# A change to a kernel

A Trainium2 kernel in raw Bass. Each change is traced through the code before it is run; then its result is given, and at the end why.

## The inputs

The reference program's inputs, by name, type and shape:

~~~text
x: float32 [50000, 256]
src: int32 [50000]
dst: int32 [50000]
edge_type_2: int32 [50000]
L0_gnn_W_rel: float32 [2, 256, 256]
L0_gnn_b_rel: float32 [2, 256]
L0_gnn_W_ih: float32 [1024, 256]
L0_gnn_b_ih: float32 [1024]
L0_gnn_b_hh: float32 [1024]
L0_gnn_W1: float32 [128, 256]
L0_gnn_b1: float32 [128]
L0_gnn_W2: float32 [128, 128]
L0_gnn_b2: float32 [128]
L0_gnn_W3: float32 [256, 128]
L0_gnn_b3: float32 [256]
~~~

## The kernel

This version passes the check below. Parts that the changes do not touch are left out, as marked.

~~~python
import concourse.bass as bass
from concourse import mybir
from contextlib import ExitStack
F32 = mybir.dt.float32
F16 = mybir.dt.float16
I32 = mybir.dt.int32
ALU = mybir.AluOpType
ACT = mybir.ActivationFunctionType
P = 128
D = 256
KH = D // P
NODES = 50000
EDGES = 50000
NUM_REL = 2
LN_EPS = 1e-5
BLOCKS = 4
ROWS = 125
COLS = EDGES // BLOCKS // ROWS
PAIR = 2 * P
BLOCK_PAIRS = (ROWS * COLS + 2 * (PAIR - 1)) // PAIR
BLOCK_TILES = 2 * BLOCK_PAIRS
BLOCK_SLOTS = BLOCK_PAIRS * PAIR
PAIRS = BLOCKS * BLOCK_PAIRS
TILES = 2 * PAIRS
PARTS = 3
SRC_LOW, DST_LOW = 5, 10
DST_HIGH = NODES.bit_length() - DST_LOW
assert max(NODES.bit_length() - SRC_LOW, SRC_LOW + DST_HIGH, DST_LOW) <= 11
BATCH = 10
BATCHES = COLS // BATCH
SPARE = 65536.0
FAR = 1.0e6
AGG_ROWS = -(-(NODES + PAIR) // P) * P
AGG_PART = AGG_ROWS // P * D
ZERO_REPS = 48
ZERO_W = AGG_PART // ZERO_REPS
assert ZERO_W * ZERO_REPS == AGG_PART
ZERO_DMAS = 6
UNIT = 512
UT = UNIT // P
UNITS = -(-NODES // UNIT)
CHUNKS = 6
WEIGHT_LOADS = 14
CHUNK_ROWS = [0, 512, 768, 128, 640, 896]
RH = D // 2
AGG_SCALE = 2.0 ** -6
class At:
    def __init__(self, j, u, unroll):
        self.j, self.u, self.unroll = j, u, unroll
    def __add__(self, off):
        return At(self.j, self.u + off, self.unroll)
    def __sub__(self, off):
        return At(self.j, self.u - off, self.unroll)
    @property
    def n(self):
        return self.j * self.unroll + self.u
    def slot(self, ring):
        assert self.unroll % ring == 0
        return self.u % ring
    def turn(self, ring):
        return self.j * (self.unroll // ring) + self.u // ring
    def within(self, count):
        return not isinstance(self.j, int) or 0 <= self.n < count
def wait_from(eng, sem, value):
    if not isinstance(value, int) or value > 0:
        eng.wait_ge(sem, value)
def run_steps(eng, first, loop_from, loop_to, last, unroll, step):
    for n in range(first, loop_from):
        step(At(0, n, unroll))
    with eng.Fori(loop_from // unroll, loop_to // unroll) as j:
        for u in range(unroll):
            step(At(j, u, unroll))
    for n in range(loop_to, last):
        step(At(0, n, unroll))
def build(nc, x, src, dst, rel, w_rel, b_rel, w_ih, b_ih, b_hh, w1, b1, w2, b2, w3, b3, out):
    ctx = ExitStack()
    with ctx:
        ctx.enter_context(nc.allow_non_contiguous_dma(reason="bias columns, once"))
        def sb(name, shape, dt=F32):
            return ctx.enter_context(nc.sbuf_tensor(name, shape, dt))
        def sem(name):
            return ctx.enter_context(nc.semaphore(name))
        bank = [ctx.enter_context(nc.psum_tensor(f"bank{i}", [P, 512], F32)) for i in range(8)]
        agg = nc.dram_tensor("agg", (AGG_ROWS, D), F32).ap()
        dst_rows = nc.dram_tensor("dst_rows", (TILES, P), F32).ap()
# ... lines 86 to 97 left out
        REL_W = KH * 2 * D
# ... lines 99 to 108 left out
        b1_col = sb("b1_col", [P, 1])
        b2_col = sb("b2_col", [P, 1])
# ... lines 111 to 129 left out
        before = sb("before", [P, 4, 2])
# ... lines 131 to 134 left out
        def tmp(name, shape, dt=F32):
            return prep_ctx.enter_context(nc.sbuf_tensor(name, shape, dt))
        upper = tmp("upper", [P, P])
        zeros = tmp("zeros", [P, ZERO_W])
# ... lines 139 to 150 left out
        parts_i = tmp("parts_i", [ROWS, PARTS, BLOCKS * COLS], I32)
        mixed_i = tmp("mixed_i", [ROWS, 2, BLOCKS * COLS], I32)
        dst_1 = tmp("dst_1", [ROWS, BLOCKS * COLS], I32)
        parts16 = tmp("parts16", [ROWS, PARTS, BLOCKS * COLS], F16)
        iota16 = tmp("iota16", [ROWS, P, BATCH], F16)
        hot_lane = tmp("hot_lane", [ROWS, 2, P, BATCH], F16)
        hot_is = tmp("hot_is", [ROWS, 2, BLOCK_TILES, BATCH], F16)
        hot_tile = tmp("hot_tile", [ROWS, 2, PARTS, BLOCK_TILES, BATCH], F16)
# ... lines 159 to 185 left out
        x1 = sb("x1", [P, UNIT])
        x1_hi = sb("x1_hi", [P, UNIT], F16)
        x1_lo = sb("x1_lo", [P, UNIT], F16)
        x2 = sb("x2", [P, UNIT])
        x2_hi = sb("x2_hi", [P, UNIT], F16)
        x2_lo = sb("x2_lo", [P, UNIT], F16)
        y = sb("y", [P, 2, UT, D])
        edges_in = sem("edges_in")
        weights_in = sem("weights_in")
        consts = sem("consts")
        zero_tile = sem("zero_tile")
        agg_zeroed = sem("agg_zeroed")
# ... lines 198 to 201 left out
        hot_is_ready = sem("hot_is_ready")
        iota_ready = sem("iota_ready")
        hot_ready = sem("hot_ready")
        hot_last_ready = sem("hot_last_ready")
        hot_used = sem("hot_used")
# ... lines 207 to 245 left out
        sum_done = sem("sum_done")
        summed_ready = sem("summed_ready")
        agg_loaded = [sem(f"agg_loaded{i}") for i in range(2)]
        x_added = [sem(f"x_added{i}") for i in range(2)]
        stored = [sem(f"stored{i}") for i in range(2)]
        row_hi_ready = sem("row_hi_ready")
        row_ready = sem("row_ready")
        row_hi_cleared = sem("row_hi_cleared")
# ... lines 254 to 263 left out
        x1_done = sem("x1_done")
        x1_f_ready = sem("x1_f_ready")
        x1_hi_ready = sem("x1_hi_ready")
        x1_ready = sem("x1_ready")
        x2_done = sem("x2_done")
        x2_f_ready = sem("x2_f_ready")
# ... lines 270 to 290 left out
        GROUPS = weight_groups()
        W_BANK = [bank[4 + g % 4] for g in range(len(GROUPS))]
        def part_view(b, lo, hi, k):
            v = b[:, lo:hi]
            return v.rearrange("p (k o) -> p k o", k=k) if k > 1 else v
        B_T, B_H, B_M, B_G = (bank[0:2], bank[2:4], bank[4:6], bank[6:8])
        N_C, N_X, N_Y = (bank[2:5], bank[5], bank[6:8])
        EDGE_RUN = dict(loop_from=8, loop_to=PAIRS - 8, unroll=4)
        NODE_RUN = dict(loop_from=4, loop_to=UNITS - 4, unroll=2)
        def unit_rows(u):
            return min(u * UNIT, NODES - UNIT) if isinstance(u, int) else u * UNIT
        def unit_view(t, u):
            return t[bass.ds(unit_rows(u), UNIT), :].rearrange("(p t) d -> p t d", t=UT)
        block = ctx.enter_context(nc.Block())
        @block.sync
        def _(sp):
            for i, t in enumerate((src, dst, rel)):
                sp.dma_start(edge_i[:, i, :, :], t.rearrange("(b p c) -> p b c", b=BLOCKS, c=COLS)).then_inc(edges_in, 16)
            for r in range(NUM_REL):
                sp.dma_start(rel_nat[:, r, :, :], w_rel[r, :, :].rearrange("(c p) i -> p c i", p=P)).then_inc(weights_in, 16)
            for c in range(CHUNKS // KH):
                row = CHUNK_ROWS[c]
                sp.dma_start(ih_nat[:, c::CHUNKS // KH, :],
                             w_ih[row:row + D, :].rearrange("(h p) i -> p h i", p=P)).then_inc(weights_in, 16)
            sp.dma_start(w1_nat[:, :], w1).then_inc(weights_in, 16)
            sp.dma_start(w2_nat[:, :], w2).then_inc(weights_in, 16)
            sp.dma_start(w3_nat[:, :, :], w3.rearrange("(c p) i -> p c i", p=P)).then_inc(weights_in, 16)
            sp.wait_ge(src_slots_ready, 1)
            def step(at):
                k = at + 6
                if k.within(PAIRS):
                    wait_from(sp, gathered[k.slot(4)], k.turn(4) * 32)
                    sp.dma_start(src_ring[:, k.slot(4), :],
                                 src_slot[:, bass.ds(k.n * 2, 2)]).then_inc(src_loaded[k.slot(4)], 16)
                k = at
                if isinstance(k.n, int) and k.n == 0:
                    sp.wait_ge(dst_row_ready, 1)
                    sp.dma_start(dst_rows.rearrange("(b t) p -> t b p", b=BLOCKS),
                                 dst_row_sb[:, :, :]).then_inc(dst_rows_stored, 16)
                    sp.wait_ge(dst_rows_stored, 16)
                if k.within(PAIRS):
                    wait_from(sp, same_ready, k.n - 3)
                    sp.dma_start(dst_ring[:, k.slot(4), :],
                                 dst_rows[bass.ds(k.n * 2, 2), :].rearrange("t p -> (t p)").partition_broadcast(P)
                                 ).then_inc(dst_loaded[k.slot(4)], 16)
            run_steps(sp, -6, last=PAIRS, step=step, **EDGE_RUN)
            sp.wait_ge(scattered, 32 * PAIRS)
            def node_step(at):
                k = at + 1
                if k.within(UNITS):
                    sp.wait_ge(row_hi_ready, k.n + 1)
                    sp.sem_inc(row_hi_cleared, 1)
                    wait_from(sp, chunk_done, (k.n - 1) * CHUNKS)
                    sp.sem_inc(row_hi_cleared, 1)
                    sp.dma_start_transpose(a_hi[:, k.slot(2), :, :, :].rearrange("p t h n -> p (t h) n"),
                                           row_hi[:, k.slot(2), :, :].rearrange("p t d -> p (t d)")
                                           ).then_inc(a_hi_turned[k.slot(2)], 16)
                    sp.wait_ge(row_ready, k.n + 1)
                    sp.sem_inc(row_cleared, 1)
                    sp.dma_start_transpose(a_lo[:, k.slot(2), :, :, :].rearrange("p t h n -> p (t h) n"),
                                           row_lo[:, k.slot(2), :, :].rearrange("p t d -> p (t d)")
                                           ).then_inc(a_lo_turned[k.slot(2)], 16)
                k = at + 3
                if k.within(UNITS):
                    wait_from(sp, row_ready, k.n - 1)
                    sp.dma_start(agg_in[:, k.slot(2), :, :], unit_view(agg, k.n)).then_inc(agg_loaded[k.slot(2)], 16)
                k = at - 3
                if k.within(UNITS):
                    sp.wait_ge(x_added[k.slot(2)], 16 * (k.turn(2) + 1))
                    if isinstance(k.n, int) and k.n == UNITS - 1:
                        sp.wait_ge(stored[(k - 1).slot(2)], 16 * ((k - 1).turn(2) + 1))
                    sp.dma_start(unit_view(out, k.n), y[:, k.slot(2), :, :]).then_inc(stored[k.slot(2)], 16)
            run_steps(sp, -3, last=UNITS + 3, step=node_step, **NODE_RUN)
            for s in range(2):
                sp.wait_ge(stored[s], 16 * len(range(s, UNITS, 2)))
        @block.gpsimd
        def _(pool):
            nc.gpsimd.iota(iotaf[:, :], [[1, P]], base=0, channel_multiplier=0,
                           allow_small_or_imprecise_dtypes=True)
            nc.gpsimd.iota(part_id[:, :], [[1, 1]], base=0, channel_multiplier=1,
                           allow_small_or_imprecise_dtypes=True)
            nc.gpsimd.iota(spare_row[:, :], [[P, 2]], base=NODES, channel_multiplier=1,
                           allow_small_or_imprecise_dtypes=True)
            nc.gpsimd.iota(pair_start[:, :, :], [[0, BLOCKS], [PAIR, BLOCK_PAIRS]], base=0, channel_multiplier=0,
                           allow_small_or_imprecise_dtypes=True)
            nc.gpsimd.memset(ones[:, :], 1.0)
            nc.gpsimd.memset(ones16[:, :], 1.0)
            nc.gpsimd.memset(eps[:, :], LN_EPS).then_inc(consts, 1)
            def times_last_part(n, q):
                pool.wait_ge(hot_is_ready, n + 1)
                wait_from(pool, hot_used, n - 1)
                nc.gpsimd.tensor_tensor(hot_tile[:, q, PARTS - 1, :, :], hot_is[:, q, :, :],
                                        parts16[:, PARTS - 1, bass.ds(n * BATCH, BATCH)].unsqueeze(1).to_broadcast(
                                            [ROWS, BLOCK_TILES, BATCH]), ALU.mult).then_inc(hot_last_ready, 1)
            times_last_part(0, 0)
            times_last_part(1, 1)
            with pool.Fori(1, BLOCKS * BATCHES // 2) as g:
                for q in range(2):
                    times_last_part(g * 2 + q, q)
            def step(at):
                k = at - 4
                if k.within(PAIRS):
                    pool.wait_ge(idx_ready, k.n + 1)
                    pool.wait_ge(summed_ready, k.n + 1)
                    if isinstance(k.n, int) and k.n == 0:
                        pool.wait_ge(agg_zeroed, 16 * ZERO_DMAS)
                    wait_from(pool, scattered, k.n * 32)
                    pool.sem_inc(scatters_cleared, 1)
                    for t in range(2):
                        nc.gpsimd.indirect_dma_start(
                            out=agg[:, :],
                            out_offset=bass.IndirectOffsetOnAxis(ap=scatter_idx[:, k.slot(4), t:t + 1], axis=0),
                            in_=summed[:, k.slot(2), t, :], in_offset=None, compute_op=ALU.add).then_inc(scattered, 16)
                k = at + 4
                if k.within(PAIRS):
                    pool.wait_ge(src_loaded[k.slot(4)], 16 * (k.turn(4) + 1))
                    wait_from(pool, normed, k.n - 3)
                    pool.sem_inc(gathers_cleared, 1)
                    for t in range(2):
                        nc.gpsimd.indirect_dma_start(
                            out=xg[:, k.slot(4), t, :], out_offset=None, in_=x[:, :],
                            in_offset=bass.IndirectOffsetOnAxis(ap=src_ring[:, k.slot(4), t:t + 1], axis=0)
                        ).then_inc(gathered[k.slot(4)], 16)
            run_steps(pool, -4, last=PAIRS + 4, step=step, **EDGE_RUN)
            def node_step(at):
                k = at - 2
                if k.within(UNITS):
                    pool.wait_ge(y_ready, k.n + 1)
                    nc.gpsimd.dma_start(out=y[:, k.slot(2), :, :], in_=unit_view(x, k.n),
                                        accum_op=ALU.add).then_inc(x_added[k.slot(2)], 16)
            run_steps(pool, 2, last=UNITS + 2, step=node_step, **NODE_RUN)
        @block.scalar
        def _(act):
            act.dma_start(brel_row[:, :], b_rel.rearrange("r d -> (r d)").partition_broadcast(2)).then_inc(weights_in, 16)
            act.dma_start(bih_col[:, :], b_ih.rearrange("(c p) -> p c", p=P)).then_inc(weights_in, 16)
            act.dma_start(bhh_col[:, :], b_hh.rearrange("(c p) -> p c", p=P)).then_inc(weights_in, 16)
            act.dma_start(b1_col[:, :], b1.rearrange("(p c) -> p c", c=1)).then_inc(weights_in, 16)
            act.dma_start(b2_col[:, :], b2.rearrange("(p c) -> p c", c=1)).then_inc(weights_in, 16)
            act.dma_start(b3_all[:, :], b3.partition_broadcast(P)).then_inc(weights_in, 16)
            act.wait_ge(zero_tile, 1)
            act.wait_ge(edges_in, 48)
            act.wait_ge(weights_in, 16 * WEIGHT_LOADS)
            agg_z = agg.rearrange("(p r) d -> p (r d)", p=P).rearrange("p (n w) -> p n w", w=ZERO_W)
            per = ZERO_REPS // ZERO_DMAS
            for i in range(ZERO_DMAS):
                act.dma_start(agg_z[:, i * per:(i + 1) * per, :],
                              zeros[:, :].unsqueeze(1).to_broadcast([P, per, ZERO_W])).then_inc(agg_zeroed, 16)
            act.wait_ge(consts, 1)
            nc.scalar.copy(iota16[:, :, :], iotaf[0:ROWS, :].unsqueeze(2).to_broadcast([ROWS, P, BATCH])).then_inc(iota_ready, 1)
            for g, (_, targets) in enumerate(GROUPS):
                act.wait_ge(w_turned, g + 1)
                for lo, hi, to_hi, _, k in targets:
                    last = nc.scalar.copy(to_hi, part_view(W_BANK[g], lo, hi, k))
                last.then_inc(w_hi, 1)
            for b in range(BLOCKS):
                act.wait_ge(block_placed, b + 1)
                nc.scalar.copy(placed[:, :, b * BLOCK_TILES:(b + 1) * BLOCK_TILES],
                               bank[b][:, 0:PARTS * BLOCK_TILES].rearrange("p (n t) -> p n t", n=PARTS)).then_inc(block_out, 1)
            def step(at):
                k = at - 4
                if k.within(PAIRS):
                    act.wait_ge(sum_done, k.n + 1)
                    wait_from(act, scattered, (k.n - 1) * 32)
                    nc.scalar.copy(summed[:, k.slot(2), :, :].rearrange("p t d -> p (t d)"),
                                   B_G[k.slot(2)][:, :]).then_inc(summed_ready, 1)
                k = at
                if k.within(PAIRS):
                    act.wait_ge(s_turned, k.n + 1)
                    nc.scalar.activation(s_hi[:, k.slot(2), :], B_T[k.slot(2)][:, :], ACT.Relu).then_inc(s_hi_ready, 1)
                k = at - 3
                if k.within(PAIRS):
                    act.wait_ge(same_before_ready, k.n + 1)
                    nc.scalar.activation(count_tmp[:, k.slot(2), 0, :], same_before[:, k.slot(2), 0, :], ACT.Copy,
                                         accum_out=before[:, k.slot(4), 0:1])
                    nc.scalar.activation(count_tmp[:, k.slot(2), 1:3, :], same_before[:, k.slot(2), 1:3, :], ACT.Copy,
                                         accum_out=before[:, k.slot(4), 1:2]).then_inc(before_ready, 1)
                k = at + 2
                if k.within(PAIRS):
                    act.wait_ge(var_ready, k.n + 1)
                    nc.scalar.activation(std[:, k.slot(2), :], mean_var[:, k.slot(4), :, 1], ACT.Sqrt,
                                         bias=eps[:, 0:1]).then_inc(std_ready, 1)
                k = at - 1
                if k.within(PAIRS):
                    act.wait_ge(h_done, k.n + 1)
                    nc.scalar.activation(h_hi[:, k.slot(2), :], B_H[k.slot(2)][:, :], ACT.Relu).then_inc(h_hi_ready, 1)
                k = at + 1
                if k.within(PAIRS):
                    act.wait_ge(shift_ready, k.n + 1)
                    for t in range(2):
                        last = nc.scalar.activation(xn[:, k.slot(2), t, :], xg[:, k.slot(4), t, :], ACT.Identity,
                                                    bias=shift[:, k.slot(2), t:t + 1], scale=rstd[:, k.slot(2), t:t + 1])
                    last.then_inc(normed, 1)
                k = at - 2
                if k.within(PAIRS):
                    act.wait_ge(m_done, k.n + 1)
                    nc.scalar.activation(m_hi[:, k.slot(2), :], B_M[k.slot(2)][:, :], ACT.Relu).then_inc(m_hi_ready, 1)
            run_steps(act, -2, last=PAIRS + 4, step=step, **EDGE_RUN)
            def gate(k, c):
                half = c // 3
                to, fn = ((g_i, ACT.Sigmoid), (g_g, ACT.Tanh), (g_o, ACT.Sigmoid))[c % 3]
                act.wait_ge(chunk_done, k.n * CHUNKS + c + 1)
                col = CHUNK_ROWS[c] // P
                nc.scalar.activation(to[:, half, :], N_C[c % 3][:, :], fn,
                                     bias=gate_b[:, col:col + 1], scale=1.0 / AGG_SCALE).then_inc(gate_ready, 1)
            def tanh_cell(k, half):
                act.wait_ge(cell_ready, k.n * KH + half + 1)
                nc.scalar.activation(tcell[:, half, :], cell[:, half, :], ACT.Tanh).then_inc(tcell_ready, 1)
            def node_step(at):
                k = at + 1
                if k.within(UNITS):
                    act.wait_ge(agg_loaded[k.slot(2)], 16 * (k.turn(2) + 1))
                    wait_from(act, a_hi_turned[k.slot(2)], 16 * k.turn(2))
                    nc.scalar.mul(row_hi[:, k.slot(2), :, :], agg_in[:, k.slot(2), :, :], AGG_SCALE).then_inc(row_hi_ready, 1)
                if at.within(UNITS):
                    for c in range(3):
                        gate(at, c)
                    tanh_cell(at, 0)
                k = at - 1
                if k.within(UNITS):
                    act.wait_ge(x1_done, k.n + 1)
                    nc.scalar.activation(x1[:, :], N_X[:, :], ACT.Relu, bias=b1_col[:, 0:1]).then_inc(x1_f_ready, 1)
                if at.within(UNITS):
                    gate(at, 3)
                if at.within(UNITS):
                    gate(at, 4)
                k = at - 1
                if k.within(UNITS):
                    act.wait_ge(x2_done, k.n + 1)
                    nc.scalar.activation(x2[:, :], N_X[:, :], ACT.Relu, bias=b2_col[:, 0:1]).then_inc(x2_f_ready, 1)
                if at.within(UNITS):
                    gate(at, 5)
                    tanh_cell(at, 1)
            run_steps(act, -1, last=UNITS + 1, step=node_step, **NODE_RUN)
        @block.vector
        def _(dve):
            done = [0]
            def chained(ins):
                done[0] += 1
                ins.then_inc(prep, 1)
                dve.wait_ge(prep, done[0])
            nc.vector.memset(zeros[:, :], 0.0).then_inc(zero_tile, 1)
            dve.wait_ge(consts, 1)
            nc.vector.tensor_scalar(ident[:, :], iotaf[:, :], part_id[:, 0:1], None, ALU.is_equal)
# ... lines 534 to 576 left out
            chained(nc.vector.tensor_scalar(tile_i[:, :, :], slot_i[:, :, :], 7, None, ALU.arith_shift_right))
            chained(nc.vector.tensor_copy(tile16[:, :], tile_i[:, :, :].rearrange("p b c -> p (b c)")))
            chained(nc.vector.tensor_scalar(tile_i[:, :, :], slot_i[:, :, :], P - 1, None, ALU.bitwise_and))
            nc.vector.tensor_copy(parts16[:, :, :], parts_i[:, :, :])
            chained(nc.vector.tensor_copy(lane16[:, :], tile_i[:, :, :].rearrange("p b c -> p (b c)")))
            for g, (_, targets) in enumerate(GROUPS):
                dve.wait_ge(w_hi, g + 1)
                for lo, hi, to_hi, to_lo, k in targets:
                    last = nc.vector.tensor_tensor(to_lo, part_view(W_BANK[g], lo, hi, k), to_hi, ALU.subtract)
                last.then_inc(w_lo, 1)
            dve.wait_ge(weights_in, 16 * WEIGHT_LOADS)
            nc.vector.tensor_tensor(gate_b[:, :], bih_col[:, :], bhh_col[:, :], ALU.add)
            chained(nc.vector.tensor_copy(brel_hi[:, :], brel_row[:, :]))
            chained(nc.vector.tensor_tensor(brel_parts[0:2, :], brel_row[:, :], brel_hi[:, :], ALU.subtract))
            nc.vector.tensor_copy(brel_parts[0:1, :], brel_hi[0:1, :]).then_inc(bias_ready, 1)
            def over(ap, width):
                return ap.unsqueeze(1).to_broadcast([ROWS, width, BATCH])
            def is_tile(n, q):
                wait_from(dve, hot_ready, n - 1)
                wait_from(dve, hot_last_ready, n - 1)
                nc.vector.tensor_tensor(hot_is[:, q, :, :], iota16[:, 0:BLOCK_TILES, :],
                                        over(tile16[:, bass.ds(n * BATCH, BATCH)], BLOCK_TILES),
                                        ALU.is_equal).then_inc(hot_is_ready, 1)
            def times_parts(n, q):
                dve.wait_ge(hot_is_ready, n + 1)
                wait_from(dve, hot_used, n - 1)
                for i in range(PARTS - 1):
                    nc.vector.tensor_tensor(hot_tile[:, q, i, :, :], hot_is[:, q, :, :],
                                            over(parts16[:, i, bass.ds(n * BATCH, BATCH)], BLOCK_TILES), ALU.mult)
                nc.vector.tensor_tensor(hot_lane[:, q, :, :], iota16[:, :, :],
                                        over(lane16[:, bass.ds(n * BATCH, BATCH)], P),
                                        ALU.is_equal).then_inc(hot_ready, 1)
# ... lines 609 to 705 left out
            run_steps(dve, -3, last=PAIRS + 3, step=step, **EDGE_RUN)
            def cell_of(k, half):
                dve.wait_ge(gate_ready, k.n * CHUNKS + half * 3 + 2)
                nc.vector.tensor_tensor(cell[:, half, :], g_i[:, half, :], g_g[:, half, :], ALU.mult).then_inc(cell_ready, 1)
            def hidden(k, half):
                dve.wait_ge(tcell_ready, k.n * KH + half + 1)
                nc.vector.tensor_tensor(hn[:, half, :], g_o[:, half, :], tcell[:, half, :], ALU.mult).then_inc(hn_f_ready, 1)
            def hidden_hi(k, half):
                dve.wait_ge(hn_f_ready, k.n * KH + half + 1)
                nc.vector.tensor_copy(hn_hi[:, k.slot(2), half, :], hn[:, half, :]).then_inc(hn_hi_ready, 1)
            def hidden_lo(k, half):
                dve.wait_ge(hn_hi_ready, k.n * KH + half + 1)
                nc.vector.tensor_tensor(hn_lo[:, k.slot(2), half, :], hn[:, half, :], hn_hi[:, k.slot(2), half, :],
                                        ALU.subtract).then_inc(hn_ready, 1)
            def result(k, part):
                rows = slice(part * UT // 2, (part + 1) * UT // 2)
                if part == 0:
                    dve.wait_ge(y_done, k.n + 1)
                    wait_from(dve, stored[k.slot(2)], 16 * k.turn(2))
                ins = nc.vector.tensor_tensor(y[:, k.slot(2), rows, :],
                                              N_Y[part][:, :].rearrange("p (t d) -> p t d", t=UT // 2),
                                              b3_all[:, :].unsqueeze(1).to_broadcast([P, UT // 2, D]), ALU.add)
                if part == 1:
                    ins.then_inc(y_ready, 1)
            def node_step(at):
                k = at + 1
                if k.within(UNITS):
                    dve.wait_ge(row_hi_ready, k.n + 1)
                    wait_from(dve, a_lo_turned[k.slot(2)], 16 * k.turn(2))
                    nc.vector.scalar_tensor_tensor(out=row_lo[:, k.slot(2), :, :], in0=agg_in[:, k.slot(2), :, :],
                                                   scalar=AGG_SCALE, in1=row_hi[:, k.slot(2), :, :],
                                                   op0=ALU.mult, op1=ALU.subtract).then_inc(row_ready, 1)
                if at.within(UNITS):
                    cell_of(at, 0)
                if (at - 2).within(UNITS):
                    result(at - 2, 0)
                if at.within(UNITS):
                    hidden(at, 0)
                if (at - 2).within(UNITS):
                    result(at - 2, 1)
                if at.within(UNITS):
                    hidden_hi(at, 0)
                k = at - 1
                if k.within(UNITS):
                    dve.wait_ge(x1_f_ready, k.n + 1)
                    nc.vector.tensor_copy(x1_hi[:, :], x1[:, :]).then_inc(x1_hi_ready, 1)
                if at.within(UNITS):
                    hidden_lo(at, 0)
                if k.within(UNITS):
                    dve.wait_ge(x1_hi_ready, k.n + 1)
                    nc.vector.tensor_tensor(x1_lo[:, :], x1[:, :], x1_hi[:, :], ALU.subtract).then_inc(x1_ready, 1)
                if at.within(UNITS):
                    cell_of(at, 1)
                k = at - 1
                if k.within(UNITS):
                    dve.wait_ge(x2_f_ready, k.n + 1)
                    nc.vector.tensor_copy(x2_hi[:, :], x2[:, :]).then_inc(x2_hi_ready, 1)
                    dve.wait_ge(x2_hi_ready, k.n + 1)
                    nc.vector.tensor_tensor(x2_lo[:, :], x2[:, :], x2_hi[:, :], ALU.subtract).then_inc(x2_ready, 1)
                if at.within(UNITS):
                    hidden(at, 1)
                    hidden_hi(at, 1)
                    hidden_lo(at, 1)
            run_steps(dve, -1, last=UNITS + 2, step=node_step, **NODE_RUN)
        @block.tensor
        def _(pe):
            pe.wait_ge(ident_ready, 1)
            pe.wait_ge(totals_ready, 1)
            nc.tensor.matmul(bank[0][:, 0:2 * BLOCKS], upper[0:ROWS, :], row_total[:, :], start=True, stop=True)
            nc.tensor.matmul(bank[0][:, 2 * BLOCKS:4 * BLOCKS], ones[0:ROWS, :], row_total[:, :],
                             start=True, stop=True).then_inc(prefix_ready, 1)
            pe.wait_ge(weights_in, 16 * WEIGHT_LOADS)
            for g, (blocks, _) in enumerate(GROUPS):
                wait_from(pe, w_lo, g - 3)
                for i, w in enumerate(blocks):
                    last = nc.tensor.transpose(W_BANK[g][:, i * P:(i + 1) * P], w, ident[:, :])
                last.then_inc(w_turned, 1)
            def place(n, b, q):
                pe.wait_ge(hot_ready, n + 1)
                pe.wait_ge(hot_last_ready, n + 1)
                for c in range(BATCH):
                    last = nc.tensor.matmul(bank[b][:, 0:PARTS * BLOCK_TILES], hot_lane[:, q, :, c],
                                            hot_tile[:, q, :, :, c].rearrange("p n t -> p (n t)"), start=False, stop=False)
                last.then_inc(hot_used, 1)
            def clear(b, start):
                return nc.tensor.matmul(bank[b][:, 0:PARTS * BLOCK_TILES], zeros[:, 0:P],
                                        zeros[:, 0:PARTS * BLOCK_TILES], start=start, stop=not start)
            pe.wait_ge(zero_tile, 1)
            pe.wait_ge(prefix_read, 1)
            for b in range(BLOCKS):
                clear(b, True)
                with pe.Fori(b * BATCHES // 2, (b + 1) * BATCHES // 2) as g:
                    for q in range(2):
                        place(g * 2 + q, b, q)
                clear(b, False).then_inc(block_placed, 1)
            pe.wait_ge(w_lo, len(GROUPS))
            pe.wait_ge(dst_slots_ready, 1)
            for b in range(BLOCKS):
# ... lines 804 to 809 left out
            def products(parts):
                (a_h, a_l), (b_h, b_l) = parts
                return (a_h, b_h), (a_l, b_h), (a_h, b_l)
            def step(at):
                older, newer = (at - 2).within(PAIRS), (at - 1).within(PAIRS)
                rel_of = {}
# ... lines 816 to 876 left out
            def chunk(k, c):
                wait_from(pe, gate_ready, k.n * CHUNKS + c - 2)
                if c == 0:
                    pe.wait_ge(a_hi_turned[k.slot(2)], 16 * (k.turn(2) + 1))
                    pe.wait_ge(a_lo_turned[k.slot(2)], 16 * (k.turn(2) + 1))
                todo = []
                for kk in range(KH):
                    w = [ihT[:, kk, s, c * P:(c + 1) * P] for s in range(2)]
                    v = [t[:, k.slot(2), :, kk, :] for t in (a_hi, a_lo)]
                    todo += products((w, v))
                for i, (lhs, rhs) in enumerate(todo):
                    last = nc.tensor.matmul(N_C[c % 3][:, :], lhs, rhs, start=i == 0, stop=i == len(todo) - 1)
                last.then_inc(chunk_done, 1)
            def mlp1(k):
                pe.wait_ge(hn_ready, (k.n + 1) * KH)
                wait_from(pe, x2_f_ready, k.n)
                todo = []
                for kk in range(KH):
                    w = [w1T[:, s, kk * RH:(kk + 1) * RH] for s in range(2)]
                    v = [t[:, k.slot(2), kk, :] for t in (hn_hi, hn_lo)]
                    todo += products((w, v))
                for i, (lhs, rhs) in enumerate(todo):
                    last = nc.tensor.matmul(N_X[:, :], lhs, rhs, start=i == 0, stop=i == len(todo) - 1)
                last.then_inc(x1_done, 1)
            def mlp2(k):
                pe.wait_ge(x1_ready, k.n + 1)
                todo = products(([w2T[:, s, :] for s in range(2)], (x1_hi[:, :], x1_lo[:, :])))
                for i, (lhs, rhs) in enumerate(todo):
                    last = nc.tensor.matmul(N_X[:, :], lhs, rhs, start=i == 0, stop=i == len(todo) - 1)
                last.then_inc(x2_done, 1)
            def mlp3(k):
                pe.wait_ge(x2_ready, k.n + 1)
                wait_from(pe, y_ready, k.n)
                for t in range(UT):
                    v = [u[:, t * P:(t + 1) * P] for u in (x2_hi, x2_lo)]
                    todo = products((v, [w3T[:, s, :] for s in range(2)]))
                    for i, (lhs, rhs) in enumerate(todo):
                        last = nc.tensor.matmul(N_Y[t // 2][:, (t % 2) * D:(t % 2 + 1) * D], lhs, rhs,
                                                start=i == 0, stop=i == len(todo) - 1)
                last.then_inc(y_done, 1)
            def node_step(at):
                now, last, older = at.within(UNITS), (at - 1).within(UNITS), (at - 2).within(UNITS)
                if now:
                    chunk(at, 0)
                    chunk(at, 1)
                if older:
                    mlp3(at - 2)
                if now:
                    chunk(at, 2)
                if last:
                    mlp1(at - 1)
                if now:
                    chunk(at, 3)
                if now:
                    chunk(at, 4)
                if last:
                    mlp2(at - 1)
                if now:
                    chunk(at, 5)
            run_steps(pe, 0, last=UNITS + 2, step=node_step, **NODE_RUN)
_INS = ['x', 'src', 'dst', 'edge_type_2', 'L0_gnn_W_rel', 'L0_gnn_b_rel', 'L0_gnn_W_ih', 'L0_gnn_b_ih',
        'L0_gnn_b_hh', 'L0_gnn_W1', 'L0_gnn_b1', 'L0_gnn_W2', 'L0_gnn_b2', 'L0_gnn_W3', 'L0_gnn_b3']
def kernel(**inputs):
# ... lines 940 to 945 left out
    for name in _INS:
        a = _np.ascontiguousarray(inputs[name])
        arrays[f"in_{name}"] = a
        args.append(nc.dram_tensor(f"in_{name}", a.shape, _mybir.dt.from_np(a.dtype), kind="ExternalInput").ap())
    args.append(nc.dram_tensor("out_0", (NODES, D), _mybir.dt.float32, kind="ExternalOutput").ap())
# ... lines 951 to 954 left out
~~~

## The check

Each version is built for the chip and then run in the instruction-level simulator with its race detector on. The run must end, and the outputs must be finite and agree with the reference within bounds. A version can fail by a data race, a semaphore race, a deadlock, NaN or inf, wrong values, a read of memory that it has not written, or a refusal by the build. The simulator fills memory that was never written with NaN and refuses most reads of bytes that still belong to an earlier tile.

## Change 1, to the kernel above

~~~diff
--- before.py
+++ after.py
@@ -26,7 +26,7 @@
 SRC_LOW, DST_LOW = 5, 10
 DST_HIGH = NODES.bit_length() - DST_LOW
 assert max(NODES.bit_length() - SRC_LOW, SRC_LOW + DST_HIGH, DST_LOW) <= 11
-BATCH = 10
+BATCH = 4
 BATCHES = COLS // BATCH
 SPARE = 65536.0
 FAR = 1.0e6
@@ -44,6 +44,7 @@
 CHUNK_ROWS = [0, 512, 768, 128, 640, 896]
 RH = D // 2
 AGG_SCALE = 2.0 ** -6
+Y_SLOTS = 4
 class At:
     def __init__(self, j, u, unroll):
         self.j, self.u, self.unroll = j, u, unroll
@@ -151,7 +152,8 @@
         parts_i = tmp("parts_i", [ROWS, PARTS, BLOCKS * COLS], I32)
         mixed_i = tmp("mixed_i", [ROWS, 2, BLOCKS * COLS], I32)
         dst_1 = tmp("dst_1", [ROWS, BLOCKS * COLS], I32)
-        parts16 = tmp("parts16", [ROWS, PARTS, BLOCKS * COLS], F16)
+        parts16 = tmp("parts16", [ROWS, PARTS - 1, BLOCKS * COLS], F16)
+        last_part = tmp("last_part", [ROWS, BLOCKS * COLS])
         iota16 = tmp("iota16", [ROWS, P, BATCH], F16)
         hot_lane = tmp("hot_lane", [ROWS, 2, P, BATCH], F16)
         hot_is = tmp("hot_is", [ROWS, 2, BLOCK_TILES, BATCH], F16)
@@ -189,7 +191,7 @@
         x2 = sb("x2", [P, UNIT])
         x2_hi = sb("x2_hi", [P, UNIT], F16)
         x2_lo = sb("x2_lo", [P, UNIT], F16)
-        y = sb("y", [P, 2, UT, D])
+        y = sb("y", [P, Y_SLOTS, UT, D])
         edges_in = sem("edges_in")
         weights_in = sem("weights_in")
         consts = sem("consts")
@@ -246,8 +248,8 @@
         sum_done = sem("sum_done")
         summed_ready = sem("summed_ready")
         agg_loaded = [sem(f"agg_loaded{i}") for i in range(2)]
-        x_added = [sem(f"x_added{i}") for i in range(2)]
-        stored = [sem(f"stored{i}") for i in range(2)]
+        x_added = [sem(f"x_added{i}") for i in range(Y_SLOTS)]
+        stored = [sem(f"stored{i}") for i in range(Y_SLOTS)]
         row_hi_ready = sem("row_hi_ready")
         row_ready = sem("row_ready")
         row_hi_cleared = sem("row_hi_cleared")
@@ -294,9 +296,9 @@
             v = b[:, lo:hi]
             return v.rearrange("p (k o) -> p k o", k=k) if k > 1 else v
         B_T, B_H, B_M, B_G = (bank[0:2], bank[2:4], bank[4:6], bank[6:8])
-        N_C, N_X, N_Y = (bank[2:5], bank[5], bank[6:8])
+        N_X1, N_C, N_X2, N_Y = (bank[1], bank[2:5], bank[5], bank[6:8])
         EDGE_RUN = dict(loop_from=8, loop_to=PAIRS - 8, unroll=4)
-        NODE_RUN = dict(loop_from=4, loop_to=UNITS - 4, unroll=2)
+        NODE_RUN = dict(loop_from=4, loop_to=UNITS - 6, unroll=4)
         def unit_rows(u):
             return min(u * UNIT, NODES - UNIT) if isinstance(u, int) else u * UNIT
         def unit_view(t, u):
@@ -315,6 +317,14 @@
             sp.dma_start(w1_nat[:, :], w1).then_inc(weights_in, 16)
             sp.dma_start(w2_nat[:, :], w2).then_inc(weights_in, 16)
             sp.dma_start(w3_nat[:, :, :], w3.rearrange("(c p) i -> p c i", p=P)).then_inc(weights_in, 16)
+            sp.wait_ge(zero_tile, 1)
+            sp.wait_ge(edges_in, 48)
+            sp.wait_ge(weights_in, 16 * WEIGHT_LOADS)
+            agg_z = agg.rearrange("(p r) d -> p (r d)", p=P).rearrange("p (n w) -> p n w", w=ZERO_W)
+            per = ZERO_REPS // ZERO_DMAS
+            for i in range(ZERO_DMAS):
+                sp.dma_start(agg_z[:, i * per:(i + 1) * per, :],
+                              zeros[:, :].unsqueeze(1).to_broadcast([P, per, ZERO_W])).then_inc(agg_zeroed, 16)
             sp.wait_ge(src_slots_ready, 1)
             def step(at):
                 k = at + 6
@@ -354,15 +364,13 @@
                 if k.within(UNITS):
                     wait_from(sp, row_ready, k.n - 1)
                     sp.dma_start(agg_in[:, k.slot(2), :, :], unit_view(agg, k.n)).then_inc(agg_loaded[k.slot(2)], 16)
-                k = at - 3
-                if k.within(UNITS):
-                    sp.wait_ge(x_added[k.slot(2)], 16 * (k.turn(2) + 1))
-                    if isinstance(k.n, int) and k.n == UNITS - 1:
-                        sp.wait_ge(stored[(k - 1).slot(2)], 16 * ((k - 1).turn(2) + 1))
-                    sp.dma_start(unit_view(out, k.n), y[:, k.slot(2), :, :]).then_inc(stored[k.slot(2)], 16)
-            run_steps(sp, -3, last=UNITS + 3, step=node_step, **NODE_RUN)
-            for s in range(2):
-                sp.wait_ge(stored[s], 16 * len(range(s, UNITS, 2)))
+                k = at - 4
+                if k.within(UNITS):
+                    sp.wait_ge(x_added[k.slot(Y_SLOTS)], 16 * (k.turn(Y_SLOTS) + 1))
+                    sp.dma_start(unit_view(out, k.n), y[:, k.slot(Y_SLOTS), :, :]).then_inc(stored[k.slot(Y_SLOTS)], 16)
+            run_steps(sp, -3, last=UNITS + 4, step=node_step, **NODE_RUN)
+            for s in range(Y_SLOTS):
+                sp.wait_ge(stored[s], 16 * len(range(s, UNITS, Y_SLOTS)))
         @block.gpsimd
         def _(pool):
             nc.gpsimd.iota(iotaf[:, :], [[1, P]], base=0, channel_multiplier=0,
@@ -376,17 +384,6 @@
             nc.gpsimd.memset(ones[:, :], 1.0)
             nc.gpsimd.memset(ones16[:, :], 1.0)
             nc.gpsimd.memset(eps[:, :], LN_EPS).then_inc(consts, 1)
-            def times_last_part(n, q):
-                pool.wait_ge(hot_is_ready, n + 1)
-                wait_from(pool, hot_used, n - 1)
-                nc.gpsimd.tensor_tensor(hot_tile[:, q, PARTS - 1, :, :], hot_is[:, q, :, :],
-                                        parts16[:, PARTS - 1, bass.ds(n * BATCH, BATCH)].unsqueeze(1).to_broadcast(
-                                            [ROWS, BLOCK_TILES, BATCH]), ALU.mult).then_inc(hot_last_ready, 1)
-            times_last_part(0, 0)
-            times_last_part(1, 1)
-            with pool.Fori(1, BLOCKS * BATCHES // 2) as g:
-                for q in range(2):
-                    times_last_part(g * 2 + q, q)
             def step(at):
                 k = at - 4
                 if k.within(PAIRS):
@@ -416,8 +413,8 @@
                 k = at - 2
                 if k.within(UNITS):
                     pool.wait_ge(y_ready, k.n + 1)
-                    nc.gpsimd.dma_start(out=y[:, k.slot(2), :, :], in_=unit_view(x, k.n),
-                                        accum_op=ALU.add).then_inc(x_added[k.slot(2)], 16)
+                    nc.gpsimd.dma_start(out=y[:, k.slot(Y_SLOTS), :, :], in_=unit_view(x, k.n),
+                                        accum_op=ALU.add).then_inc(x_added[k.slot(Y_SLOTS)], 16)
             run_steps(pool, 2, last=UNITS + 2, step=node_step, **NODE_RUN)
         @block.scalar
         def _(act):
@@ -427,14 +424,6 @@
             act.dma_start(b1_col[:, :], b1.rearrange("(p c) -> p c", c=1)).then_inc(weights_in, 16)
             act.dma_start(b2_col[:, :], b2.rearrange("(p c) -> p c", c=1)).then_inc(weights_in, 16)
             act.dma_start(b3_all[:, :], b3.partition_broadcast(P)).then_inc(weights_in, 16)
-            act.wait_ge(zero_tile, 1)
-            act.wait_ge(edges_in, 48)
-            act.wait_ge(weights_in, 16 * WEIGHT_LOADS)
-            agg_z = agg.rearrange("(p r) d -> p (r d)", p=P).rearrange("p (n w) -> p n w", w=ZERO_W)
-            per = ZERO_REPS // ZERO_DMAS
-            for i in range(ZERO_DMAS):
-                act.dma_start(agg_z[:, i * per:(i + 1) * per, :],
-                              zeros[:, :].unsqueeze(1).to_broadcast([P, per, ZERO_W])).then_inc(agg_zeroed, 16)
             act.wait_ge(consts, 1)
             nc.scalar.copy(iota16[:, :, :], iotaf[0:ROWS, :].unsqueeze(2).to_broadcast([ROWS, P, BATCH])).then_inc(iota_ready, 1)
             for g, (_, targets) in enumerate(GROUPS):
@@ -442,6 +431,18 @@
                 for lo, hi, to_hi, _, k in targets:
                     last = nc.scalar.copy(to_hi, part_view(W_BANK[g], lo, hi, k))
                 last.then_inc(w_hi, 1)
+            def times_last_part(n, q):
+                act.wait_ge(hot_is_ready, n + 1)
+                wait_from(act, hot_used, n - 1)
+                for c in range(BATCH):
+                    last = nc.scalar.activation(hot_tile[:, q, PARTS - 1, :, c], hot_is[:, q, :, c], ACT.Copy,
+                                                scale=last_part[:, bass.ds(n * BATCH + c, 1)])
+                last.then_inc(hot_last_ready, 1)
+            for n in range(2):
+                times_last_part(n, n % 2)
+            with act.Fori(1, BLOCKS * BATCHES // 2) as g:
+                for q in range(2):
+                    times_last_part(g * 2 + q, q)
             for b in range(BLOCKS):
                 act.wait_ge(block_placed, b + 1)
                 nc.scalar.copy(placed[:, :, b * BLOCK_TILES:(b + 1) * BLOCK_TILES],
@@ -504,21 +505,19 @@
                 if at.within(UNITS):
                     for c in range(3):
                         gate(at, c)
+                k = at - 1
+                if k.within(UNITS):
+                    act.wait_ge(x1_done, k.n + 1)
+                    nc.scalar.activation(x1[:, :], N_X1[:, :], ACT.Relu, bias=b1_col[:, 0:1]).then_inc(x1_f_ready, 1)
+                if at.within(UNITS):
                     tanh_cell(at, 0)
+                    for c in range(3, CHUNKS):
+                        gate(at, c)
                 k = at - 1
                 if k.within(UNITS):
-                    act.wait_ge(x1_done, k.n + 1)
-                    nc.scalar.activation(x1[:, :], N_X[:, :], ACT.Relu, bias=b1_col[:, 0:1]).then_inc(x1_f_ready, 1)
+                    act.wait_ge(x2_done, k.n + 1)
+                    nc.scalar.activation(x2[:, :], N_X2[:, :], ACT.Relu, bias=b2_col[:, 0:1]).then_inc(x2_f_ready, 1)
                 if at.within(UNITS):
-                    gate(at, 3)
-                if at.within(UNITS):
-                    gate(at, 4)
-                k = at - 1
-                if k.within(UNITS):
-                    act.wait_ge(x2_done, k.n + 1)
-                    nc.scalar.activation(x2[:, :], N_X[:, :], ACT.Relu, bias=b2_col[:, 0:1]).then_inc(x2_f_ready, 1)
-                if at.within(UNITS):
-                    gate(at, 5)
                     tanh_cell(at, 1)
             run_steps(act, -1, last=UNITS + 1, step=node_step, **NODE_RUN)
         @block.vector
@@ -577,7 +576,8 @@
             chained(nc.vector.tensor_scalar(tile_i[:, :, :], slot_i[:, :, :], 7, None, ALU.arith_shift_right))
             chained(nc.vector.tensor_copy(tile16[:, :], tile_i[:, :, :].rearrange("p b c -> p (b c)")))
             chained(nc.vector.tensor_scalar(tile_i[:, :, :], slot_i[:, :, :], P - 1, None, ALU.bitwise_and))
-            nc.vector.tensor_copy(parts16[:, :, :], parts_i[:, :, :])
+            nc.vector.tensor_copy(parts16[:, :, :], parts_i[:, 0:PARTS - 1, :])
+            nc.vector.tensor_copy(last_part[:, :], parts_i[:, PARTS - 1, :])
             chained(nc.vector.tensor_copy(lane16[:, :], tile_i[:, :, :].rearrange("p b c -> p (b c)")))
             for g, (_, targets) in enumerate(GROUPS):
                 dve.wait_ge(w_hi, g + 1)
@@ -600,9 +600,10 @@
             def times_parts(n, q):
                 dve.wait_ge(hot_is_ready, n + 1)
                 wait_from(dve, hot_used, n - 1)
-                for i in range(PARTS - 1):
-                    nc.vector.tensor_tensor(hot_tile[:, q, i, :, :], hot_is[:, q, :, :],
-                                            over(parts16[:, i, bass.ds(n * BATCH, BATCH)], BLOCK_TILES), ALU.mult)
+                nc.vector.tensor_tensor(hot_tile[:, q, 0:PARTS - 1, :, :],
+                                        hot_is[:, q, :, :].unsqueeze(1).to_broadcast([ROWS, PARTS - 1, BLOCK_TILES, BATCH]),
+                                        parts16[:, :, bass.ds(n * BATCH, BATCH)].unsqueeze(2).to_broadcast(
+                                            [ROWS, PARTS - 1, BLOCK_TILES, BATCH]), ALU.mult)
                 nc.vector.tensor_tensor(hot_lane[:, q, :, :], iota16[:, :, :],
                                         over(lane16[:, bass.ds(n * BATCH, BATCH)], P),
                                         ALU.is_equal).then_inc(hot_ready, 1)
@@ -719,13 +720,13 @@
                                         ALU.subtract).then_inc(hn_ready, 1)
             def result(k, part):
                 rows = slice(part * UT // 2, (part + 1) * UT // 2)
-                if part == 0:
+                if part == 1:
                     dve.wait_ge(y_done, k.n + 1)
-                    wait_from(dve, stored[k.slot(2)], 16 * k.turn(2))
-                ins = nc.vector.tensor_tensor(y[:, k.slot(2), rows, :],
+                    wait_from(dve, stored[k.slot(Y_SLOTS)], 16 * k.turn(Y_SLOTS))
+                ins = nc.vector.tensor_tensor(y[:, k.slot(Y_SLOTS), rows, :],
                                               N_Y[part][:, :].rearrange("p (t d) -> p t d", t=UT // 2),
                                               b3_all[:, :].unsqueeze(1).to_broadcast([P, UT // 2, D]), ALU.add)
-                if part == 1:
+                if part == 0:
                     ins.then_inc(y_ready, 1)
             def node_step(at):
                 k = at + 1
@@ -735,38 +736,36 @@
                     nc.vector.scalar_tensor_tensor(out=row_lo[:, k.slot(2), :, :], in0=agg_in[:, k.slot(2), :, :],
                                                    scalar=AGG_SCALE, in1=row_hi[:, k.slot(2), :, :],
                                                    op0=ALU.mult, op1=ALU.subtract).then_inc(row_ready, 1)
+                if (at - 3).within(UNITS):
+                    result(at - 3, 0)
                 if at.within(UNITS):
                     cell_of(at, 0)
-                if (at - 2).within(UNITS):
-                    result(at - 2, 0)
+                k = at - 1
+                if k.within(UNITS):
+                    dve.wait_ge(x1_f_ready, k.n + 1)
+                    nc.vector.tensor_copy(x1_hi[:, :], x1[:, :]).then_inc(x1_hi_ready, 1)
+                    dve.wait_ge(x1_hi_ready, k.n + 1)
+                    nc.vector.tensor_tensor(x1_lo[:, :], x1[:, :], x1_hi[:, :], ALU.subtract).then_inc(x1_ready, 1)
                 if at.within(UNITS):
                     hidden(at, 0)
+                    hidden_hi(at, 0)
+                    cell_of(at, 1)
                 if (at - 2).within(UNITS):
                     result(at - 2, 1)
                 if at.within(UNITS):
-                    hidden_hi(at, 0)
-                k = at - 1
-                if k.within(UNITS):
-                    dve.wait_ge(x1_f_ready, k.n + 1)
-                    nc.vector.tensor_copy(x1_hi[:, :], x1[:, :]).then_inc(x1_hi_ready, 1)
-                if at.within(UNITS):
                     hidden_lo(at, 0)
-                if k.within(UNITS):
-                    dve.wait_ge(x1_hi_ready, k.n + 1)
-                    nc.vector.tensor_tensor(x1_lo[:, :], x1[:, :], x1_hi[:, :], ALU.subtract).then_inc(x1_ready, 1)
-                if at.within(UNITS):
-                    cell_of(at, 1)
-                k = at - 1
                 if k.within(UNITS):
                     dve.wait_ge(x2_f_ready, k.n + 1)
                     nc.vector.tensor_copy(x2_hi[:, :], x2[:, :]).then_inc(x2_hi_ready, 1)
+                if at.within(UNITS):
+                    hidden(at, 1)
+                if k.within(UNITS):
                     dve.wait_ge(x2_hi_ready, k.n + 1)
                     nc.vector.tensor_tensor(x2_lo[:, :], x2[:, :], x2_hi[:, :], ALU.subtract).then_inc(x2_ready, 1)
                 if at.within(UNITS):
-                    hidden(at, 1)
                     hidden_hi(at, 1)
                     hidden_lo(at, 1)
-            run_steps(dve, -1, last=UNITS + 2, step=node_step, **NODE_RUN)
+            run_steps(dve, -1, last=UNITS + 3, step=node_step, **NODE_RUN)
         @block.tensor
         def _(pe):
             pe.wait_ge(ident_ready, 1)
@@ -794,9 +793,14 @@
             pe.wait_ge(prefix_read, 1)
             for b in range(BLOCKS):
                 clear(b, True)
-                with pe.Fori(b * BATCHES // 2, (b + 1) * BATCHES // 2) as g:
+                first, end = b * BATCHES, (b + 1) * BATCHES
+                if first % 2:
+                    place(first, b, 1)
+                with pe.Fori((first + 1) // 2, end // 2) as g:
                     for q in range(2):
                         place(g * 2 + q, b, q)
+                if end % 2:
+                    place(end - 1, b, 0)
                 clear(b, False).then_inc(block_placed, 1)
             pe.wait_ge(w_lo, len(GROUPS))
             pe.wait_ge(dst_slots_ready, 1)
@@ -889,20 +893,21 @@
                 last.then_inc(chunk_done, 1)
             def mlp1(k):
                 pe.wait_ge(hn_ready, (k.n + 1) * KH)
-                wait_from(pe, x2_f_ready, k.n)
+                wait_from(pe, x1_f_ready, k.n)
                 todo = []
                 for kk in range(KH):
                     w = [w1T[:, s, kk * RH:(kk + 1) * RH] for s in range(2)]
                     v = [t[:, k.slot(2), kk, :] for t in (hn_hi, hn_lo)]
                     todo += products((w, v))
                 for i, (lhs, rhs) in enumerate(todo):
-                    last = nc.tensor.matmul(N_X[:, :], lhs, rhs, start=i == 0, stop=i == len(todo) - 1)
+                    last = nc.tensor.matmul(N_X1[:, :], lhs, rhs, start=i == 0, stop=i == len(todo) - 1)
                 last.then_inc(x1_done, 1)
             def mlp2(k):
                 pe.wait_ge(x1_ready, k.n + 1)
+                wait_from(pe, x2_f_ready, k.n)
                 todo = products(([w2T[:, s, :] for s in range(2)], (x1_hi[:, :], x1_lo[:, :])))
                 for i, (lhs, rhs) in enumerate(todo):
-                    last = nc.tensor.matmul(N_X[:, :], lhs, rhs, start=i == 0, stop=i == len(todo) - 1)
+                    last = nc.tensor.matmul(N_X2[:, :], lhs, rhs, start=i == 0, stop=i == len(todo) - 1)
                 last.then_inc(x2_done, 1)
             def mlp3(k):
                 pe.wait_ge(x2_ready, k.n + 1)
@@ -917,22 +922,17 @@
             def node_step(at):
                 now, last, older = at.within(UNITS), (at - 1).within(UNITS), (at - 2).within(UNITS)
                 if now:
-                    chunk(at, 0)
-                    chunk(at, 1)
-                if older:
-                    mlp3(at - 2)
-                if now:
-                    chunk(at, 2)
+                    for c in range(4):
+                        chunk(at, c)
                 if last:
                     mlp1(at - 1)
                 if now:
-                    chunk(at, 3)
-                if now:
-                    chunk(at, 4)
+                    for c in range(4, CHUNKS):
+                        chunk(at, c)
+                if older:
+                    mlp3(at - 2)
                 if last:
                     mlp2(at - 1)
-                if now:
-                    chunk(at, 5)
             run_steps(pe, 0, last=UNITS + 2, step=node_step, **NODE_RUN)
 _INS = ['x', 'src', 'dst', 'edge_type_2', 'L0_gnn_W_rel', 'L0_gnn_b_rel', 'L0_gnn_W_ih', 'L0_gnn_b_ih',
         'L0_gnn_b_hh', 'L0_gnn_W1', 'L0_gnn_b1', 'L0_gnn_W2', 'L0_gnn_b2', 'L0_gnn_W3', 'L0_gnn_b3']
~~~

### Trace

1. The diff, in order.
- `BATCH` 10 to 4: `BATCHES`, `iota16`, `hot_lane`, `hot_is`, `hot_tile` and all batch loops.
- `Y_SLOTS = 4`: `y`, `x_added`, `stored` go from 2 to 4 slots.
- `parts16` keeps two parts; a new fp32 `last_part` holds the third.
- `N_X` splits into `N_X1 = bank[1]` and `N_X2 = bank[5]`; `NODE_RUN` becomes unroll 4, loop_to `UNITS - 6`.
- The zeroing DMAs of `agg` move from act to sp.
- The store moves from `at - 3` to `at - 4`, and the `k.n == UNITS - 1` wait on `stored` goes.
- `times_last_part` moves from pool to act, as activations with a pointer scale.
- Act, DVE and PE node steps are reordered; `y_ready` moves to part 0 of `result`.
- `times_parts` becomes one multiply over two parts; `place` gets odd-count handling.
- `mlp1` waits on `x1_f_ready`, `mlp2` additionally on `x2_f_ready`.

2. Batch counts. `COLS` = 50000/4/125 = 100, so `BATCHES` = 25 and the total is 100. PE block 0: `Fori(0, 12)` gives 0..23, then `place(24, 0, 0)`. Block 1: `place(25, 1, 1)`, then `Fori(13, 25)` gives 26..49. Block 2: 50..73, then 74 with q 0. Block 3: 75 with q 1, then 76..99. Every q equals n % 2 and each batch occurs once. Act does 0, 1, then `Fori(1, 50)`, 2..99. The DVE driver loop is left out.

3. Does the activation read ready data? `last_part` is written by DVE before the `chained` copy of `lane16`, and `hot_is_ready` comes from later DVE work. `act.wait_ge(hot_is_ready, n + 1)` covers both operands. The write to `hot_tile[:, q, 2]` waits for `hot_used` n-1, so PE has finished batch n-2 of that slot. `hot_last_ready` is bumped by the last of four activations on a FIFO engine, and both `is_tile` and `place` wait on it. The Trainium skill states that ScalarE takes a per-partition scale pointer; `last_part[:, ds(.., 1)]` is [125, 1] fp32.

4. Could act's new place deadlock? Act now finishes all 100 batches before `block_placed` 1. PE does not wait for `block_out` in `place`, and blocks use separate banks 0..3, so PE goes on. Whether the unseen DVE loop waits on `block_out` is not shown.

5. The fused multiply: output `hot_tile[:, q, 0:2]` is [125, 2, 100, 4], with three free dims; `parts16` has steps 400, 0, 1. That is a three-dim pattern, and both inputs start at partition 0. Legal in form.

6. Zeroing on sp. `zero_tile`, 48 edge counts and 14 loads (2+3+3 on sp, 6 on act) are all issued without depending on sp's later work. Pool still waits `agg_zeroed` 96 before the first scatter. Closed.

7. Node loop ranges. `UNITS` = 98; the loop covers steps 4..91 with j 1..22. Offsets inside reach at+3 = 94 and at-4 = 0, both valid. 4 % 2 and 4 % 4 satisfy `slot`. At step 4, `at - 4` has turn j-1 = 0, slot 0: wait 16. Tail steps are plain ints.

8. PE/act/DVE middle step s = 10. PE: chunk 0..3 need at most `gate_ready` 61; act gives gates 0..2 (63). `mlp1(9)` needs `hn_ready` 20 (DVE step 9) and `x1_f_ready` 9. Act then does x1(9); DVE has issued `result(7, 0)` (making `y_ready` 8) and `cell_of(10, 0)`, so `tanh_cell(10, 0)` goes. Chunks 4, 5 need 62 and 63. `mlp3(8)` needs `x2_ready` 9 and `y_ready` 8: met. `mlp2(9)` needs `x1_ready` 10 from DVE, issued before `hidden(10, 0)`: met. DVE `cell_of(10, 1)` needs 65, given by gates 3, 4. `result(8, 1)` needs `y_done` 9: met. `x2_f_ready` 10 then follows, and `hidden(10, 1)`. No cycle.

9. Overwrites under the split banks. Is x1 overwritten while DVE still reads it? x1(k) needs `x1_done` from `mlp1(k)`, which PE issues after `mlp2(k-1)` waited `x1_ready` k. x1_hi(k) against `mlp2(k-1)`: the same chain, with matmuls completing in order as the Trainium skill states. x2(k) needs `mlp2(k)`, which follows `mlp3(k-1)` and its wait `x2_ready` k. x2_hi(k) against `mlp3(k-1)`: via `x2_done`. `g_o[0]` at gate(s, 2): act passed `tanh_cell(s-1, 1)`, whose `cell_of` DVE issues after `hidden(s-1, 0)`. `g_o[1]` at gate(s, 5): x1(s-1) already required `hn_ready` 2s. All ordered.

10. `y` and its banks. Part 1 runs at DVE step k+2 with both waits; part 0 at k+3 raises `y_ready`, on the in-order VectorE queue. `mlp3(k+1)` waits `y_ready` k+1, so banks 6 and 7 are drained. Reuse of slot k % 4 waits `stored` 16 * turn, which unit k-4 supplies. Good.

11. The removed final wait. What was `sp.wait_ge(stored[(k - 1).slot(2)], ...)` at `UNITS - 1` for? `unit_rows(97)` = min(49664, 49488) = 49488, while unit 96 covers 49152..49663. Both stores write output rows 49488..49663, 176 rows. Sp step 100 issues store 96 (into `stored[0]`); step 101 waits only `x_added[1]` >= 16 * 25 and issues store 97.

12. Does another wait carry store 96 into store 97? `x_added` for 97 follows `y_ready` 98, hence `result(97, 1)`, which waits `stored[1]` >= 16 * 24, meaning unit 93. Nothing there mentions `stored[0]` turn 24 of unit 96. At steps 100 and 101, `at + 1` and `at + 3` are out of range, so sp adds no other wait. The only wait for `stored[0]` at 16 * 25 is after `run_steps`. The Trainium skill states that two DMAs on one queue are not ordered in their writes; only the completion semaphore orders them. So the two stores overlap in DRAM unordered.

13. Do equal values excuse it? Both units compute the same rows from the same inputs, so final numbers likely agree. The check runs a race detector on accesses, and two unordered writes to one range remain a race.

14. Other places: the SBUF growth of `y` is 8 KiB per partition, the batch buffers shrink, and the total cannot be formed. Bank 1 at node start: sp waits `scattered` for all 200 pairs first, long after `B_T` was consumed.

15. Forecast: dependencies and counts on the engines hold. The surviving fault is the pair of final stores, issued one step apart with no completion wait on every schedule. A data race in DRAM is expected, met at the end of the run.

Verdict before the run: it fails with a data race (chance of passing: 13 in 100).

### Result

The version failed with a data race.

~~~text
RaceCondition: Single-core race (core 0)
WRITE(out_0) without proper synchronization with prior op WRITE(out_0) that updates stored0 to 400, but this WRITE only waited on stored0 >= 384. Both are SDMA packets (numbered per (queue, engine) ring, over the whole run, in the order their producers registered them): prior is packets on HWDGE queue of SP (qSPDynamicHW) engines 0,1,2,3,4,5,6,7,8,9,10,11,12,13,14,15 (#808 on engine 0); current is packets on HWDGE queue of SP (qSPDynamicHW) engines 0,1,2,3,4,5,6,7,8,9,10,11,12,13,14,15 (#809 on engine 0): the two DMAs spray these bytes over their engines differently (or the simulator does not  [cut]
Prior Instruction I-482 :  SP DMACopy wait:S[x_added0]>=400 out=[dt.float32@out_0_set+12582912:[[1024, 128], [1, 1024]]] in=[dt.float32@y_set:[[4096, 128], [1, 1024]]] queue=qSPDynamicHW mode=Copy oob_is_err=True cce_op=AluOpType.bypass single_packet=False ant_dge_precooked=True  update:S[stored0]+=16
Current Instruction I-484 :  SP DMACopy wait:S[x_added1]>=400 out=[dt.float32@out_0_set+12668928:[[1024, 128], [1, 1024]]] in=[dt.float32@y_set+1024:[[4096, 128], [1, 1024]]] queue=qSPDynamicHW mode=Copy oob_is_err=True cce_op=AluOpType.bypass single_packet=False ant_dge_precooked=True  update:S[stored1]+=16
~~~

## Trying a fix

Steps 11 and 12 found this fault. Prior I-482 is the store of unit 96, which takes stored0 to 400; current I-484 is the store of unit 97. The wait on stored0 >= 384 that the message credits is one unit-92 completion short of covering unit 96.

~~~diff
--- before.py
+++ after.py
@@ -368,4 +368,6 @@
                 if k.within(UNITS):
                     sp.wait_ge(x_added[k.slot(Y_SLOTS)], 16 * (k.turn(Y_SLOTS) + 1))
+                    if isinstance(k.n, int) and k.n == UNITS - 1:
+                        sp.wait_ge(stored[(k - 1).slot(Y_SLOTS)], 16 * ((k - 1).turn(Y_SLOTS) + 1))
                     sp.dma_start(unit_view(out, k.n), y[:, k.slot(Y_SLOTS), :, :]).then_inc(stored[k.slot(Y_SLOTS)], 16)
             run_steps(sp, -3, last=UNITS + 4, step=node_step, **NODE_RUN)
~~~

For unit 97 the restored wait names stored[0] and 16 * 25 = 400, exactly what the stores of units 0, 4, up to 96 supply. Store 96 is already issued one step earlier and depends on nothing later, so no deadlock arises. No memory is added. The race was met at the last pair of stores, so nearly all other work has run; value errors remain the main open risk. Chance of passing: 92 in 100.

The patched version passed the check.

The run confirms that the restored wait removes the race and that no other fault follows in the simulator; the patched version was not run on a chip. The patch cures the fault, giving up only the overlap of the last two stores. "one unit-92 completion short" is wrong: unit 92's store brings `stored[0]` to 384, and what is missing is unit 96's own 16. The printed lines show no other place to mend.

## Why change 1 failed

The deciding rule is in the Trainium skill's DMA page: DMAs on one queue are not ordered in their writes; only the full completion semaphore orders them. Before the change, the special wait for `UNITS - 1` on the previous unit's `stored` semaphore protected the shared rows.

On a chip the order is likewise undefined. Yet both units compute the shared rows from the same inputs through the same operations, at other positions in the tile, so either order should leave the same values; corruption is unlikely (not run).

The trace in hindsight. The forecast was right, with the right cause. The deciding steps 11 and 12 hold, and step 13 rightly refused to let equal values close the case.

Steps 3 and 4 rested on left-out DVE code. The patched version keeps every other change, so the simulator accepts the moved activations, odd batches, split banks and zeroing; this settles nothing about the chip.

To carry over. When a store loop is re-slotted or delayed and a special wait for the last unit disappears, work out the rows of the clamped last unit against the one before it: of overlapping DMA writes, on one queue or on several, the earlier one must be known complete before the later one is issued, as here by a wait for the earlier store's full completion count.
